# A change to a kernel

A Trainium2 kernel in Tile. Each change is traced through the code before it is run; then its result is given, and at the end why.

## The inputs

From the reference program:

~~~python
kernel_name = 'mk_xattn_seq_d4_seqx_r4_b4bd35'
~~~

The reference program's inputs, by name, type and shape:

~~~text
x: float32 [4, 512, 512]
ctx_2048: float32 [4, 512, 512]
mask_Bx1xSxS2_ff0: float32 [4, 1, 512, 512]
mask_BxS2_ik0: int32 [4, 512]
L0_xattn_Wq: float32 [512, 512]
L0_xattn_bq: float32 [512]
L0_xattn_Wk: float32 [512, 128]
L0_xattn_bk: float32 [128]
L0_xattn_Wv: float32 [512, 128]
L0_xattn_bv: float32 [128]
L0_xattn_Wo: float32 [512, 512]
L0_xattn_bo: float32 [512]
L0_xattn_gamma: float32 [512]
L0_xattn_beta: float32 [512]
L1_xattn_ln1_w: float32 [512]
L1_xattn_ln1_b: float32 [512]
L1_xattn_ln2_w: float32 [512]
L1_xattn_ln2_b: float32 [512]
L1_xattn_maa_x: float32 [512]
L1_xattn_maa_w: float32 [512]
L1_xattn_maa_k: float32 [512]
L1_xattn_maa_v: float32 [512]
L1_xattn_maa_r: float32 [512]
L1_xattn_maa_g: float32 [512]
L1_xattn_maa_w1: float32 [512, 160]
L1_xattn_maa_w2: float32 [5, 32, 512]
L1_xattn_time_decay: float32 [512]
L1_xattn_decay_w1: float32 [512, 64]
L1_xattn_decay_w2: float32 [64, 512]
L1_xattn_faaaa: float32 [32, 16, 1]
L1_xattn_Wr: float32 [512, 512]
L1_xattn_Wk: float32 [512, 512]
L1_xattn_Wv: float32 [512, 512]
L1_xattn_Wg: float32 [512, 512]
L1_xattn_Wo: float32 [512, 512]
L1_xattn_gn_w: float32 [512]
L1_xattn_gn_b: float32 [512]
L1_xattn_fmaa_k: float32 [512]
L1_xattn_fmaa_r: float32 [512]
L1_xattn_fWk: float32 [512, 512]
L1_xattn_fWr: float32 [512, 512]
L1_xattn_fWv: float32 [512, 512]
L2_xattn_ln1_w: float32 [512]
L2_xattn_ln1_b: float32 [512]
L2_xattn_ln2_w: float32 [512]
L2_xattn_ln2_b: float32 [512]
L2_xattn_maa_x: float32 [512]
L2_xattn_maa_w1: float32 [512, 160]
L2_xattn_maa_w2: float32 [5, 32, 512]
L2_xattn_maa_stack: float32 [5, 512]
L2_xattn_time_decay: float32 [512]
L2_xattn_decay_w1: float32 [512, 64]
L2_xattn_decay_w2: float32 [64, 512]
L2_xattn_faaaa: float32 [32, 16]
L2_xattn_Wr: float32 [512, 512]
L2_xattn_Wk: float32 [512, 512]
L2_xattn_Wv: float32 [512, 512]
L2_xattn_Wg: float32 [512, 512]
L2_xattn_Wo: float32 [512, 512]
L2_xattn_gn_w: float32 [512]
L2_xattn_gn_b: float32 [512]
L2_xattn_ffn_maa_k: float32 [512]
L2_xattn_ffn_maa_r: float32 [512]
L2_xattn_ffn_Wk: float32 [512, 512]
L2_xattn_ffn_Wr: float32 [512, 512]
L2_xattn_ffn_Wv: float32 [512, 512]
L3_xattn_q_w: float32 [512, 512]
L3_xattn_q_b: float32 [512]
L3_xattn_kv_w: float32 [512, 1024]
L3_xattn_kv_b: float32 [1024]
L3_xattn_out_w: float32 [512, 512]
L3_xattn_out_b: float32 [512]
L3_xattn_postnorm_w: float32 [512]
L3_xattn_mlp_w1: float32 [512, 2048]
L3_xattn_mlp_b1: float32 [2048]
L3_xattn_mlp_w2: float32 [2048, 512]
L3_xattn_mlp_b2: float32 [512]
~~~

## The kernel

This version passes the check below. Parts that the changes do not touch are left out, as marked.

~~~python
from contextlib import ExitStack
import concourse.bass as bass
import concourse.tile as tile
from concourse import mybir
from concourse._compat import with_exitstack
from concourse.masks import make_identity
F32 = mybir.dt.float32
I32 = mybir.dt.int32
AF = mybir.ActivationFunctionType
ALU = mybir.AluOpType
AX = mybir.AxisListType
PSUM = bass.MemoryType.PSUM
P = 128
B, L, C = 4, 512, 512
KC = C // P
LT = L // P
HS = 16
TS = 256
BUFS = {"mix": 4, "cx": 3}
NW = 4
NVEC = 15
(V_MAAX, V_MAA, V_DECAY, V_LN1W, V_LN1B, V_GNW, V_GNB, V_LN2W, V_LN2B, V_FK, V_FR) = (
# ... lines 23 to 25 left out
def tile_xattn_rwkv_perceiver(ctx: ExitStack, tc: tile.TileContext, t: dict, out: bass.AP):
    nc = tc.nc
    const = ctx.enter_context(tc.tile_pool(name="const", bufs=1))
    xpool = ctx.enter_context(tc.tile_pool(name="xres", bufs=1))
    wpool = ctx.enter_context(tc.tile_pool(name="w", bufs=NW))
    ident = const.tile([P, P], F32, name="ident")
    make_identity(nc, ident)
    mhalf = const.tile([P, TS // 4], F32, name="mhalf")
    nc.gpsimd.memset(mhalf, -0.5)
    def group_mask(n, name):
        g = P // n
        m = const.tile([P, n], F32, name=name)
        nc.gpsimd.memset(m, 1.0)
        nc.gpsimd.affine_select(
            out=m, in_=m, compare_op=ALU.is_ge, fill=0.0, base=0, pattern=[[-g, n]], channel_multiplier=1
        )
        nc.gpsimd.affine_select(
            out=m, in_=m, compare_op=ALU.is_ge, fill=0.0, base=g - 1, pattern=[[g, n]], channel_multiplier=-1
        )
        return m
    mask16 = group_mask(8, "mask16")
    xn = [[xpool.tile([P, C], F32, name=f"x_{b}_{lt}") for lt in range(LT)] for b in range(B)]
    def load_w(src, name):
        w = wpool.tile([P, KC, C], F32, tag="w", name=name)
        nc.sync.dma_start(w, src.rearrange("(k p) n -> p k n", p=P))
        return w
    def row_bcast(pool, src, n, name):
        r = pool.tile([P, n], F32, name=name)
        nc.sync.dma_start(r, src[None, :].to_broadcast([P, n]))
        return r
    def mm(ps, pairs):
        for i, (lhsT, rhs) in enumerate(pairs):
            nc.tensor.matmul(ps, lhsT, rhs, start=(i == 0), stop=(i == len(pairs) - 1))
    def inv_sqrt(pool, var, n, scale, eps, tag):
        r = pool.tile([P, n], F32, tag=tag, name=tag)
        nc.vector.tensor_scalar(r, var, scale, eps, ALU.mult, ALU.add)
        nc.gpsimd.tensor_tensor(r, r, mhalf[:, :n], ALU.pow)
        return r
    def layer_norm(pool, tiles, eps, dst):
        n = len(tiles)
        mv = pool.tile([P, n, 2], F32, tag="ln_mv", name="ln_mv")
        for i, x in enumerate(tiles):
            st = pool.tile([P, 6], F32, tag="ln_st", name="ln_st", bufs=2)
            nc.vector.bn_stats(st, x)
            nc.vector.bn_aggr(mv[:, i, :], st)
        rstd = inv_sqrt(pool, mv[:, :, 1], n, 1.0, eps, "ln_rs")
        for i, x in enumerate(tiles):
            nc.vector.tensor_scalar(dst[i], x, mv[:, i, 0:1], rstd[:, i : i + 1], ALU.subtract, ALU.mult)
    psum = {}
    def psum_tile(shape, name):
        pool, tag = psum["p"]
        return pool.tile(shape, F32, tag=tag, name=name)
    def layer0(ahead, ep):
        NG, NKV, HD = 4, 8, 16
        NR = 4
        with (
            tc.tile_pool(name="l0c", bufs=1) as cp,
            tc.tile_pool(name="l0b", bufs=2) as bp,
            tc.tile_pool(name="l0s", bufs=2) as sp,
            tc.tile_pool(name="l0ps", bufs=7, space=PSUM) as ps_s,
            tc.tile_pool(name="l0po", bufs=1, space=PSUM) as ps_o,
        ):
            wk = cp.tile([P, KC, P], F32, name="wk")
            nc.sync.dma_start(wk, t["L0_Wk"].rearrange("(k p) n -> p k n", p=P))
            bk = cp.tile([P, 1], F32, name="bk")
            nc.sync.dma_start(bk, t["L0_bk"][:, None])
            bq = cp.tile([P, NG], F32, name="bq")
# ... lines 93 to 95 left out
            pm2 = cp.tile([P, 2], F32, name="pm2")
            nc.vector.tensor_reduce(pm2, par, AX.X, ALU.add)
            bkm = cp.tile([P, 2], F32, name="bkm")
            nc.vector.tensor_scalar(bkm, pm2, bk, None, ALU.mult)
            one2 = cp.tile([P, 2], F32, name="one2")
# ... lines 101 to 105 left out
            mxs = cp.tile([P, 2, LT, P], F32, name="mxs")
            nc.gpsimd.memset(mxs, 0.0)
            st = {}
            FIRST, PIECE, TURN, SUMS, LAST = range(5)
            def halves(ps, pairs):
                for i, (lhsT, rhs) in enumerate(pairs):
                    if i == len(pairs) // 2:
                        yield 1, PIECE
                    nc.tensor.matmul(ps, lhsT, rhs, start=(i == 0), stop=(i == len(pairs) - 1))
            def loads(b):
                nonlocal wq, wv, bv
                d = st[b] = {"q": [None] * NG, "nm": [None] * LT, "nmT": [None] * LT, "o2": None}
                cT = d["cT"] = wpool.tile([P, KC, L], F32, tag="w", name="cT")
# ... lines 119 to 122 left out
                xT = d["xT"] = wpool.tile([P, KC, L], F32, tag="w", name="xT")
                nc.sync.dma_start(xT, t["xT"][:, b * L : (b + 1) * L].rearrange("(k p) n -> p k n", p=P))
                if wv is None:
                    wv = cp.tile([P, KC, P], F32, name="wv")
# ... lines 127 to 129 left out
            def mask(b, lt):
                nm = st[b]["nm"][lt] = bp.tile([P, L], F32, tag="nm", name="nm", bufs=5)
                nc.sync.dma_start(nm, t["mask0"][b, 0, lt * P : (lt + 1) * P, :])
            def residual(b):
                nonlocal wo, bo, gamma, beta
                if wo is None:
                    wo = load_w(t["L0_Wo"], "l0_wo")
                    bo = row_bcast(cp, t["L0_bo"], C, "bo")
                    gamma = row_bcast(cp, t["L0_gamma"], C, "gamma")
                    beta = row_bcast(cp, t["L0_beta"], C, "beta")
                for lt in range(LT):
                    nc.sync.dma_start(xn[b][lt], t["x"][b, lt * P : (lt + 1) * P, :])
                st[b]["rows"] = bo, gamma, beta
            def rows_again(b):
                rows = wpool.tile([P, KC, C], F32, tag="w", name="rows")
                for i, n in enumerate(("bo", "gamma", "beta")):
                    nc.sync.dma_start(rows[:, i], t["L0_" + n][None, :].to_broadcast([P, C]))
                st[b]["rows"] = rows[:, 0], rows[:, 1], rows[:, 2]
                st[b]["o3"] = sp.tile([P, LT, KC, P], F32, tag="aT", name="o3s", bufs=5)
            def keys(b):
                d = st[b]
                km = d["km"] = bp.tile([P, 2, L], F32, tag="km", name="km")
                pk = ps_s.tile([P, L], F32, tag="s", name="pk")
                yield from halves(pk, [(wk[:, k, :], d["cT"][:, k, :]) for k in range(KC)])
                for a in range(2):
                    nc.scalar.activation(
                        km[:, a, :], pk, AF.Identity, bias=bkm[:, a : a + 1], scale=pm2[:, a : a + 1]
                    )
            def vals(b):
                d = st[b]
                vp = d["vp"] = bp.tile([P, LT, NKV, 2 * HD], F32, tag="vp", name="vp")
                nc.gpsimd.memset(vp, 0.0)
                nc.gpsimd.memset(vp[:, :, :, HD : HD + 1], 1.0)
                pv = ps_s.tile([P, LT, NKV, HD], F32, tag="s", name="pv")
# ... lines 164 to 174 left out
            def query(b, g):
                d = st[b]
                q = d["q"][g] = bp.tile([P, L], F32, tag="q", name="q", bufs=3)
                pq = ps_s.tile([P, L], F32, tag="s", name="pq")
                yield from halves(pq, [(wq[:, k, g * P : (g + 1) * P], d["xT"][:, k, :]) for k in range(KC)])
                nc.scalar.activation(q, pq, AF.Identity, bias=bq[:, g : g + 1], scale=0.25)
            def maskT(b, s):
                d = st[b]
                pt = ps_s.tile([P, L], F32, tag="s", name="ptm")
                for lt in range(LT):
                    nc.tensor.transpose(pt[:, lt * P : (lt + 1) * P], d["nm"][lt][:, s * P : (s + 1) * P], ident)
                nmT = d["nmT"][s] = bp.tile([P, L], F32, tag="nmT", name="nmT", bufs=5)
                nc.scalar.copy(nmT, pt)
            def scores(u):
# ... lines 189 to 191 left out
                for r in range(NR):
                    rs = slice(32 * r, 32 * r + 32)
                    psc = ps_s.tile([P, L], F32, tag="s", name="psc")
# ... lines 195 to 203 left out
                for r in range(NR):
                    sc = sp.tile([P, L], F32, tag="sc", name="sc", bufs=1)
# ... lines 206 to 209 left out
            def lowered(u):
                b, g, a, _ = u
                d = st[b]
                pt = ps_s.tile([P, LT, P], F32, tag="s", name="pmx")
                for lt in range(LT):
                    nc.tensor.transpose(pt[:, lt, :], mxs[:, a, lt, :], ident)
                q2 = d["q2", a] = sp.tile([P, L], F32, tag="q2", name="q2")
                nc.vector.tensor_tensor(q2, d["q"][g], pt.rearrange("p l q -> p (l q)"), ALU.subtract)
            def turned(u, s, aT):
                b, g, a, _ = u
                d = st[b]
                w = sp.tile([P, NR, L], F32, tag="aT", name="aT", bufs=5)
                aT.append(w)
                nmT = d["nmT"][s]
                n = NR if u == units[-1] else 1
                for r in range(NR):
                    rs = slice(32 * r, 32 * r + 32)
                    pst = ps_s.tile([P, L], F32, tag="s", name="pst")
                    nc.tensor.matmul(
                        pst,
                        d["km"][rs, a, s * P : (s + 1) * P],
                        d["q2", a][rs, :],
                        start=True,
                        stop=True,
                        tile_position=(32 * r, 0),
                    )
                    if r < n:
                        nc.vector.tensor_tensor(w[:, r, :], pst, nmT, ALU.add)
                    else:
                        nc.scalar.copy(w[:, r, :], pst)
                if n < NR:
                    nc.gpsimd.tensor_tensor(
                        w[:, n:, :], w[:, n:, :], nmT[:, None, :].to_broadcast([P, NR - n, L]), ALU.add
                    )
            def weights(s, aT):
                w = aT[s].rearrange("p r l -> p (r l)")
                nc.scalar.activation(w, w, AF.Exp)
            def values(u, aT, po, s):
                b, g, a, _ = u
                for r in range(NR):
                    nc.tensor.matmul(
                        po[32 * r : 32 * r + 32, :],
                        st[b]["vp"][:, s, 2 * r + a, :],
                        aT[s][:, r, :],
                        start=(s == 0),
                        stop=(s == LT - 1),
                        tile_position=(0, 32 * r),
                    )
            def outputs(u, po):
                b, g, a, _ = u
                d = st[b]
                o1 = sp.tile([P, L], F32, tag="o1", name="o1")
                nc.scalar.copy(o1, po)
                yield 1, PIECE
                pn = ps_s.tile([P, LT, NR, 2 * HD], F32, tag="s", name="pn")
# ... lines 265 to 269 left out
                if d["o2"] is None:
                    d["o2"] = [
                        sp.tile([P, NR, 2, NG, HD], F32, tag="o2", name="o2", bufs=2 * LT) for _ in range(LT)
                    ]
                rs = sp.tile([P, LT, NR], F32, tag="rs", name="rs")
# ... lines 275 to 282 left out
            def finish(b, lt):
# ... lines 284 to 288 left out
                pt = ps_s.tile([P, KC, P], F32, tag="s", name="pt2")
                for k in range(KC):
                    nc.tensor.transpose(pt[:, k, :], o2[:, k * P : (k + 1) * P], ident)
                y = st[b]["o3"][:, lt] if final else sp.tile([P, KC, P], F32, tag="o1", name="o3")
                nc.scalar.copy(y, pt)
                yield (1 + lt if final else 2), PIECE
                pp = ps_s.tile([P, C], F32, tag="s", name="pp")
# ... lines 296 to 304 left out
                mv = ep.tile([P, 2, 2], F32, tag="mv_mix", name="ln_mv")[:, 0]
                s6 = ep.tile([P, 6], F32, tag="ln_st", name="ln_st", bufs=4)
# ... lines 307 to 314 left out
            NU = len(units) // B
            todo = {}
            def later(i, ph, f, *args):
                todo.setdefault((i, ph), []).append(lambda: f(*args))
            def spread(i, gen):
                at = next(gen, None)
                if at:
                    later(i + at[0], at[1], spread, i + at[0], gen)
            def piece(i, f, *args):
                later(i, PIECE, lambda: spread(i, f(*args)))
            def values_of(u, aT, s, box):
                if s == 0:
                    box.append(ps_o.tile([P, L], F32, tag="o", name="po"))
                values(u, aT, box[0], s)
            def outputs_of(i, u, box):
                spread(i, outputs(u, box[0]))
# ... lines 331 to 381 left out
    def recurrent(lp, ep):
        NI = 4
        NT = TS // P
        units = [(li, b, hf) for li in (1, 2) for b in range(B) for hf in range(L // TS)]
        orders = {1: "wkvrg", 2: "kwvrg"}
        G = 2 * NI
        TP = TS // 2
        EARLY, SOON, MID, LATE = range(4)
        mp = sp = pvr = pyp = W = A = None
        k32 = group_mask(32, "k32")
        ksel = lp.tile([P, 4, 32], F32, name="ksel")
        nc.vector.tensor_copy(ksel, k32[:, None, :].to_broadcast([P, 4, 32]))
        kself = ksel.rearrange("p a h -> p (a h)")
        g32 = lp.tile([P, 32], F32, name="g32")
        nc.vector.tensor_reduce(g32, ident.rearrange("p (a h) -> p h a", a=4), AX.X, ALU.add)
        gm32 = lp.tile([P, 32], F32, name="gm32")
        nc.vector.tensor_scalar(gm32, g32, 1.0 / HS, None, ALU.mult)
        vsel = lp.tile([P, 32, 4], F32, name="vsel")
        nc.vector.tensor_copy(vsel, g32[:, :, None].to_broadcast([P, 32, 4]))
        vself = vsel.rearrange("p h a -> p (h a)")
        gsel = lp.tile([P, 4, 32], F32, name="gsel")
        nc.vector.tensor_copy(gsel, g32[:, None, :].to_broadcast([P, 4, 32]))
        gself = gsel.rearrange("p a h -> p (a h)")
        gmean = lp.tile([P, P], F32, name="gmean")
        nc.vector.tensor_scalar(gmean, gself, 1.0 / HS, None, ALU.mult)
        rp = lp.tile([P, TS], F32, name="rp")
        nc.gpsimd.memset(rp, 0.0)
        stT = lp.tile([P, KC, B, 2], F32, name="stT")
# ... lines 410 to 412 left out
        def load_small(li):
            n = f"L{li}_"
            d = small[li] = {}
            vec = d["vec"] = lp.tile([P, KC, NVEC], F32, tag="vec", name=n + "vec", bufs=2)
            nc.sync.dma_start(vec, t[n + "vec"].rearrange("(k p) v -> p k v", p=P))
            vk = d["vk"] = lp.tile([P, NI, NVEC], F32, tag="veck", name=n + "veck", bufs=2)
            nc.sync.dma_start(vk, t[n + "vec"].rearrange("(p i) v -> p i v", i=NI))
            u = d["u"] = lp.tile([P, NI], F32, tag="u", name=n + "u", bufs=2)
            nc.sync.dma_start(u, t[n + "u"].rearrange("h (a i) -> (h a) i", i=NI))
            vp = lp.tile([P, NI, NVEC], F32, tag="vecp", name=n + "vecp", bufs=1)
# ... lines 423 to 426 left out
            gn = d["gn"] = lp.tile([P, NI, 2], F32, tag="gnv", name=n + "gn", bufs=2)
            nc.vector.tensor_scalar(gn, vp[:, :, V_GNW : V_GNB + 1], 0.5, None, ALU.mult)
            w1 = d["w1"] = lp.tile([P, KC, 160], F32, tag="w1", name=n + "w1")
            nc.sync.dma_start(w1, t[n + "maa_w1"].rearrange("(k p) n -> p k n", p=P))
            w2 = d["w2"] = lp.tile([P, C], F32, tag="w2", name=n + "w2")
            nc.sync.dma_start(w2, t[n + "maa_w2"][0:4].rearrange("f d c -> (f d) c"))
            dw1 = d["dw1"] = lp.tile([P, KC, 64], F32, tag="dw1", name=n + "dw1")
            nc.sync.dma_start(dw1, t[n + "decay_w1"].rearrange("(k p) n -> p k n", p=P))
            dw2 = d["dw2"] = lp.tile([96, C], F32, tag="dw2", name=n + "dw2")
# ... lines 436 to 439 left out
        def perm(w, i):
            return w.rearrange("p (m i) -> p i m", i=NI)[:, i]
        def flat(a):
            return a.rearrange("p a l -> p (a l)")
        def pairs(a):
            return a.rearrange("p i (m o) -> p i o m", o=2)
        def firsts(a):
            return a[:, :, :TP]
        def seconds(a):
            return a[:, :, TP:]
        def stats(tag, tiles):
            mv = ep.tile([P, NT, 2], F32, tag="mv_" + tag, name="ln_mv")
            for i, x in enumerate(tiles):
                s6 = ep.tile([P, 6], F32, tag="ln_st", name="ln_st", bufs=4)
                nc.vector.bn_stats(s6, x)
                nc.vector.bn_aggr(mv[:, i, :], s6)
            nm = mv[:, :, 0]
            nc.vector.tensor_scalar(nm, nm, -1.0, None, ALU.mult)
            rstd = inv_sqrt(ep, mv[:, :, 1], NT, 1.0, 1e-5, "rs_" + tag)
            nc.gpsimd.tensor_tensor(nm, nm, rstd, ALU.mult)
            return nm, rstd
        def scaled(tag, tiles, nm, rstd):
            if mp:
                z = mp.tile([P, NT, C], F32, tag=tag, name="z", bufs=BUFS[tag])
            else:
                z = wpool.tile([P, 2, NT, C], F32, tag="w", name="z0")[:, 0]
            for i, x in enumerate(tiles):
                nc.scalar.activation(
                    z[:, i], x, AF.Identity, bias=nm[:, i : i + 1], scale=rstd[:, i : i + 1]
                )
            return z
        def turned(z, vec, xa, wi, bi):
            for k in range(0, KC, 2):
                pt = psum_tile([P, 2, NT, P], "ptn")
                for a in range(2):
                    for i in range(NT):
                        nc.tensor.transpose(pt[:, a, i, :], z[:, i, (k + a) * P : (k + a + 1) * P], ident)
                for a in range(2):
                    nc.scalar.activation(
                        xa[:, k + a],
                        pt[:, a].rearrange("p i l -> p (i l)"),
                        AF.Identity,
                        bias=vec[:, k + a, bi : bi + 1],
                        scale=vec[:, k + a, wi : wi + 1],
                    )
        def added(dst, src):
            nc.gpsimd.dma_start(dst, src, accum_op=ALU.add)
        def shift(sx, cur, before):
            nc.gpsimd.tensor_tensor(sx[:, :, 1:], cur[:, :, : TS - 1], cur[:, :, 1:], ALU.subtract)
            nc.gpsimd.tensor_tensor(sx[:, :, 0], before, cur[:, :, 0], ALU.subtract)
        st = {}
        def mixes(q):
            li, b, hf = units[q]
            n = f"L{li}_"
            if li not in small:
                load_small(li)
            c = small[li]
            vec, order = c["vec"], orders[li]
            d = st[q] = {}
            full = [P, NI, TS]
            cur = lp.tile([P, KC, TS], F32, tag="xa", name="xa")
            tiles = xn[b][hf * NT : (hf + 1) * NT]
            nm, rstd = stats("mix", tiles)
            yield -12 if q == 1 else -10, EARLY
            z = scaled("mix", tiles, nm, rstd)
            yield -11 if q == 1 else -9, EARLY
            turned(z, vec, cur, V_LN1W, V_LN1B)
            last = d["last"] = ep.tile([P, KC], F32, tag="last", name="last")
            nc.scalar.copy(last, cur[:, :, TS - 1])
            yield -11 if q == 1 else -9, MID
            if mp:
                sx = mp.tile([P, KC, TS], F32, tag="sx", name="sx", bufs=1)
            else:
                both = wpool.tile([P, 2, KC, TS], F32, tag="w", name="sx0")
                sx, mix = both[:, 0], both[:, 1]
            shift(sx, cur, stT[:, :, b, 1] if hf == 0 else st[q - 1]["last"])
            yield (-10, EARLY) if q == 1 else (-9, LATE)
            if mp:
                mix = mp.tile([P, KC, TS], F32, tag="mix", name="mixx", bufs=BUFS["mix"])
            for k in range(KC):
                nc.vector.scalar_tensor_tensor(
                    mix[:, k], sx[:, k], vec[:, k, V_MAAX : V_MAAX + 1], cur[:, k], ALU.mult, ALU.add
                )
            yield (-10, MID) if q == 1 else (-8, EARLY)
            th = lp.tile([P, 2, TS], F32, tag="th", name="th")
            pm = psum_tile([P, TS], "pm")
            mm(pm, [(c["w1"][:, k, :P], mix[:, k, :]) for k in range(KC)])
            nc.scalar.activation(th[:, 0, :], pm, AF.Tanh)
            pm = psum_tile([P, TS], "pm")
            for k in range(KC):
                nc.tensor.matmul(
                    pm[64:96],
                    c["w1"][:, k, P:],
                    mix[:, k, :],
                    start=(k == 0),
                    stop=(k == KC - 1),
                    tile_position=(0, 64),
                )
            nc.scalar.activation(th[64:96, 1, :], pm[64:96], AF.Tanh)
            ms = {}
            def second(pair):
                for x in pair:
                    ms[x] = mp.tile([P, KC, TS], F32, tag="mix", name="mix_" + x, bufs=BUFS["mix"])
                for k in range(0, KC, 2):
                    pms = {x: psum_tile([P, 2, TS], "pmm") for x in pair}
                    for a in range(2):
                        for x in pair:
                            f = order.index(x)
                            r, w = (32 * f, c["w2"]) if f < 4 else (64, c["dw2"])
                            nc.tensor.matmul(
                                pms[x][:, a, :],
                                w[r : r + 32, (k + a) * P : (k + a + 1) * P],
                                th[r : r + 32, f // 4, :],
                                start=True,
                                stop=True,
                                tile_position=(r, 0),
                            )
                    for x in pair:
                        i = V_MAA + order.index(x)
                        for a in range(2):
                            nc.scalar.activation(
                                ms[x][:, k + a, :], pms[x][:, a, :], AF.Identity, bias=vec[:, k + a, i : i + 1]
                            )
            def mixed(pair):
                for x in pair:
                    nc.vector.tensor_tensor(ms[x], ms[x], sx, ALU.mult)
                    if q:
                        added(ms[x], cur)
                    else:
                        nc.vector.tensor_tensor(ms[x], ms[x], cur, ALU.add)
            def product(x):
                dst = d[x] = mp.tile(full, F32, tag="o_" + x, name="o_" + x, bufs=1 if x == "v" else 2)
                dst4 = dst.rearrange("p i (o m) -> p i o m", o=2)
                wx = load_w(t[n + "W" + x], n + "w" + x)
                for i in range(0, NI, 2):
                    pm = psum_tile([P, 2, TS], "pm")
                    for a in range(2):
                        if x in "kr":
                            mm(pm[:, a, :], [(perm(wx[:, k], i + a), ms[x][:, k, :]) for k in range(KC)])
                            continue
                        for k in range(KC):
                            for j in range(4):
                                nc.tensor.matmul(
                                    pm[32 * j : 32 * j + 32, a, :],
                                    wx[:, k].rearrange("p (h j i) -> p j i h", j=4, i=NI)[:, j, i + a],
                                    ms[x][:, k, :],
                                    start=(k == 0),
                                    stop=(k == KC - 1),
                                    tile_position=(0, 32 * j),
                                )
                    if x == "g":
                        nc.scalar.activation(dst[:, i : i + 2, :], pm, AF.Tanh, scale=0.5)
                        gates.append((flat(dst[:, i : i + 2, :]), flat(pm)))
                        continue
                    pm4 = pairs(pm)
                    nc.scalar.copy(dst4[:, i : i + 2], pm4)
                    if x == "r":
                        for a in range(2):
                            nc.scalar.activation(
                                ruk[:, i + a, :].rearrange("p (o m) -> p o m", o=2),
                                pm4[:, a],
                                AF.Copy,
                                scale=c["u"][:, i + a : i + a + 1],
                            )
            gates = []
            def gated():
                for dst, pm in gates:
                    nc.vector.scalar_tensor_tensor(dst, dst, 1.0, pm, ALU.add, ALU.mult)
            yield (-7, EARLY) if q == 1 else (-8, LATE)
            second("wk")
            yield -7, MID if q == 1 else EARLY
            second("vr")
            yield -7, LATE
            mixed("wk")
            yield -6, LATE
            if hf == 0:
                S = d["S"] = sp.tile([P, NI, HS], F32, tag="S", name="S")
                nc.sync.dma_start(
                    S.rearrange("p s t -> p (s t)"),
                    t["ctx"][b, 2 : 2 + HS, :].rearrange("s (q f) -> (s q) f", f=NI * HS),
                )
            pm = psum_tile([P, TS], "pm")
            mm(pm[:64], [(c["dw1"][:, k], ms["w"][:, k, :]) for k in range(KC)])
            td = sp.tile([64, TS], F32, tag="td", name="td", bufs=1)
            nc.scalar.activation(td, pm[:64], AF.Tanh)
            mixed("vr")
            yield -5, EARLY
            w = d["w"] = mp.tile(full, F32, tag="o_w", name="o_w", bufs=1)
            mg = ms["g"] = mp.tile([P, KC, TS], F32, tag="mix", name="mix_g", bufs=BUFS["mix"])
            ig = V_MAA + order.index("g")
            for i in range(0, NI, 2):
                pm, pmg = psum_tile([P, 2, TS], "pm"), psum_tile([P, 2, TS], "pmm")
                for a in range(2):
                    nc.tensor.matmul(
                        pm[:, a, :], perm(c["dw2"][:64], i + a), td, start=True, stop=True, tile_position=(0, 0)
                    )
                    nc.tensor.matmul(
                        pmg[:, a, :],
                        c["dw2"][64:96, (i + a) * P : (i + a + 1) * P],
                        th[64:96, 1, :],
                        start=True,
                        stop=True,
                        tile_position=(64, 0),
                    )
                for a in range(2):
                    nc.scalar.activation(
                        w[:, i + a, :].rearrange("p (o m) -> p o m", o=2),
                        pairs(pm)[:, a],
                        AF.Exp,
                        bias=c["vk"][:, i + a, V_DECAY : V_DECAY + 1],
                    )
                for a in range(2):
                    nc.scalar.activation(mg[:, i + a, :], pmg[:, a, :], AF.Identity, bias=vec[:, i + a, ig : ig + 1])
            nc.scalar.activation(w, w, AF.Exp, scale=-1.0)
            yield -5, MID
            product("k")
            yield -4, MID
            if q > 0:
                product("v")
            else:
                ruk = mp.tile(full, F32, tag="mix", name="ruk", bufs=BUFS["mix"])
                product("r")
            yield -4, LATE
            mixed("g")
            yield -3, MID
            if q > 0:
                ruk = mp.tile(full, F32, tag="mix", name="ruk", bufs=BUFS["mix"])
                product("r")
            else:
                product("v")
                repeated(0, 0)
            yield -2, EARLY
            k, r = d["k"], d["r"]
            nc.gpsimd.tensor_tensor(ruk, ruk, k, ALU.mult)
            rk = mp.tile([P, NI, TP], F32, tag="rk", name="rk", bufs=1)
            nc.vector.tensor_tensor(rk, seconds(r), firsts(k), ALU.mult)
            D = d["D"] = mp.tile([P, NI, TP], F32, tag="D", name="D", bufs=1)
            nc.vector.tensor_tensor(D, firsts(w), seconds(w), ALU.mult)
            nc.vector.tensor_tensor(seconds(r), seconds(r), firsts(w), ALU.mult)
            if q > 0:
                yield -2, MID
                product("g")
            yield -2, LATE
            nc.vector.tensor_tensor(firsts(k), firsts(k), seconds(w), ALU.mult)
            if q > 0:
                gated()
            yield 0, EARLY
            pm = psum_tile([P, TS + TP], "al")
            mm(pm[:, :TS], [(kself, ruk[:, i, :]) for i in range(NI)])
            mm(pm[:, TS:], [(kself, rk[:, i, :]) for i in range(NI)])
            al = sp.tile([P, TS], F32, tag="al", name="al", bufs=1)
            nc.scalar.copy(al, pm[:, :TS])
            yield 0, SOON
            nc.vector.tensor_tensor(
                rk, firsts(d["v"]), pm[:, None, TS:].to_broadcast([P, NI, TP]), ALU.mult
            )
            yield 0, LATE
            y = d["y"] = mp.tile(full, F32, tag="y", name="y")
            nc.gpsimd.tensor_tensor(y, d["v"], al[:, None, :].to_broadcast(full), ALU.mult)
            nc.gpsimd.tensor_tensor(seconds(y), seconds(y), rk, ALU.add)
            if q == 0:
                product("g")
                yield 1, LATE
                gated()
        vrs = {}
        def repeated(q, e):
            vr = vrs[q, e] = pvr.tile([P, 4, 2, TS], F32, tag="vr", name="vr")
            v = st[q]["v"]
            for a in range(4):
                rs = slice(32 * a, 32 * a + 32)
                nc.tensor.matmul(
                    vr[:, a].rearrange("p f l -> p (f l)"),
                    vself[rs],
                    flat(v[rs, 2 * e : 2 * e + 2, :]),
                    start=True,
                    stop=True,
                    tile_position=(32 * a, 0),
                )
        kvs, ys = {}, {}
        def begun(g):
            q, e, i = place(g)
            d = st[q]
            if units[q][2]:
                d["S"] = st[q - 1]["S"]
            kv = kvs[g] = mp.tile([P, 8, TP + 1], F32, tag="kv", name="kv")
            for half, dst in ((seconds, kv), (firsts, A)):
                nc.vector.tensor_tensor(
                    dst[:, :, 1:],
                    half(vrs[q, e].rearrange("p q f l -> p (q f) l")),
                    half(d["k"][:, i : i + 1, :]).to_broadcast([P, 8, TP]),
                    ALU.mult,
                )
            nc.vector.tensor_copy(quarters(kv)[:, :, :, 0], states(q)[:, i, e])
            if g == 0:
                nc.vector.tensor_tensor(flat(kv), flat(kv), flat(A), ALU.add)
            else:
                added(flat(kv), flat(A))
            nc.scalar.copy(W[g % 2][:, :, 1:], d["D"][:, i : i + 1, :].to_broadcast([P, 8, TP]))
        def place(g):
            q, j = divmod(g, G)
            return q, j // NI, j % NI
        def quarters(kv):
            return kv.rearrange("p (q f) l -> p q f l", f=2)
        def states(q):
            return st[q]["S"].rearrange("p i (q e f) -> p i e q f", e=2, f=2)
        def scan(g):
            q, e, i = place(g)
            d = st[q]
            kv = kvs.pop(g)
            nc.vector.tensor_tensor_scan(flat(kv), flat(W[g % 2]), flat(kv), 0.0, ALU.mult, ALU.add)
            if units[q][2] == 0:
                nc.vector.tensor_copy(states(q)[:, i, e], quarters(kv)[:, :, :, TP])
            for h in range(2):
                y = ys[g, h] = mp.tile([P, 4, 2, TP], F32, tag="ry", name="ry", bufs=4)
                nc.vector.tensor_tensor(
                    y,
                    kv[:, 4 * h : 4 * h + 4, None, :TP].to_broadcast([P, 4, 2, TP]),
                    d["r"][:, i].rearrange("p (o m) -> p o m", o=2)[:, None].to_broadcast([P, 4, 2, TP]),
                    ALU.mult,
                )
        def summed(g):
            q, e, i = place(g)
            d = st[q]
            if i == 0:
                d["py"] = pyp.tile([P, 2, TS], F32, tag="y", name="py")
            for a in range(4):
                nc.tensor.matmul(
                    d["py"][32 * a : 32 * a + 32],
                    k32,
                    ys[g, a // 2][:, 2 * (a % 2) : 2 * (a % 2) + 2].rearrange("p v o m -> p v (o m)"),
                    start=(i == 0),
                    stop=(i == NI - 1),
                    tile_position=(0, 32 * a),
                )
            del ys[g, 0], ys[g, 1]
        def taken(g):
            q, e, i = place(g)
            ye = st[q]["y"][:, 2 * e : 2 * e + 2, :]
            nc.vector.tensor_tensor(ye, st[q]["py"], ye, ALU.add)
        def outputs(q):
            li, b, hf = units[q]
            n = f"L{li}_"
            c, d = small[li], st[q]
            y = d["y"]
            NQ = TS // 4
            full = [P, NI, TS]
            mean = sp.tile([P, TS], F32, tag="mean", name="mean", bufs=1)
            nc.gpsimd.tensor_tensor(mean, y[:, 0, :], y[:, 1, :], ALU.add)
            yield 8, LATE
            for i in range(2, NI):
                nc.gpsimd.tensor_tensor(mean, mean, y[:, i, :], ALU.add)
            yield 9, EARLY
            pm = psum_tile([P, TS], "pmean")
            mm(pm, [(gmean, mean)])
            nc.scalar.copy(mean, pm)
            yield 9, LATE
            nc.vector.tensor_tensor(y, y, mean[:, None, :].to_broadcast(full), ALU.subtract)
            yield 10, EARLY
            sq = mp.tile(full, F32, tag="cx", name="sq", bufs=BUFS["cx"])
            nc.scalar.activation(sq, y, AF.Square)
            yield 10, SOON
            var = psum_tile([P, NQ], "var")
            for i in range(NI):
                for a in range(4):
                    nc.tensor.matmul(
                        var[32 * a : 32 * a + 32],
                        gm32,
                        sq[:, i, NQ * a : NQ * a + NQ],
                        start=(i == 0),
                        stop=(i == NI - 1),
                        tile_position=(0, 32 * a),
                    )
            yield 10, LATE
            rstd = sp.tile([P, NQ], F32, tag="gn_rs", name="gn_rs")
            nc.vector.tensor_scalar(rstd, var, 1.0, 1e-5, ALU.mult, ALU.add)
            yield 11, EARLY
            nc.gpsimd.tensor_tensor(rstd, rstd, mhalf[:, :NQ], ALU.pow)
            yield 12, LATE
            for a in range(4):
                rs = slice(32 * a, 32 * a + 32)
                nc.scalar.copy(rp[rs, NQ * a : NQ * a + NQ], rstd[rs])
            yield 13, EARLY
            pm = psum_tile([P, TS], "pbc")
            mm(pm, [(gself, rp)])
            bc = sp.tile([P, TS], F32, tag="mean", name="bc", bufs=1)
            nc.scalar.copy(bc, pm)
            yield 13, LATE
            nc.vector.tensor_tensor(y, y, bc[:, None, :].to_broadcast(full), ALU.mult)
            yield 14, EARLY
            yg = mp.tile(full, F32, tag="cx", name="yg", bufs=BUFS["cx"])
            for i in range(NI):
                nc.scalar.activation(
                    yg[:, i].rearrange("p (m o) -> p o m", o=2),
                    y[:, i].rearrange("p (o m) -> p o m", o=2),
                    AF.Identity,
                    bias=c["gn"][:, i, 1:2],
                    scale=c["gn"][:, i, 0:1],
                )
            nc.gpsimd.tensor_tensor(yg, yg, d["g"], ALU.mult)
            yield 15, MID
            wo = wpool.tile([P, NI, C], F32, tag="w", name=n + "wo")
            for a in range(4):
                nc.sync.dma_start(
                    wo[32 * a : 32 * a + 32], t[n + "Wo"].rearrange("(h a i) n -> a h i n", a=4, i=NI)[a]
                )
            pms = []
            for lt in range(NT):
                pm = psum_tile([P, C], "pm")
                mm(pm, [(yg[:, i, lt * P : (lt + 1) * P], wo[:, i, :]) for i in range(NI)])
                pms.append(pm)
            yield 15, LATE
            for lt in range(NT):
                x = xn[b][hf * NT + lt]
                nc.vector.tensor_tensor(x, pms[lt], x, ALU.add)
        def channels(q):
            li, b, hf = units[q]
            n = f"L{li}_"
            vec, d = small[li]["vec"], st[q]
            xs = xn[b][hf * NT : (hf + 1) * NT]
            nm, rstd = stats("cx", xs)
            yield 21, EARLY
            z = scaled("cx", xs, nm, rstd)
            yield 22, EARLY
            cur = mp.tile([P, KC, TS], F32, tag="xc", name="xc", bufs=1)
            turned(z, vec, cur, V_LN2W, V_LN2B)
            last = d["lastc"] = sp.tile([P, KC], F32, tag="lastc", name="lastc")
            nc.scalar.copy(last, cur[:, :, TS - 1])
            yield 22, MID
            sx = mp.tile([P, KC, TS], F32, tag="sxc", name="sxc", bufs=1)
            shift(sx, cur, stT[:, :, b, 0] if hf == 0 else st[q - 1]["lastc"])
            def shifted(name, i):
                dst = mp.tile([P, KC, TS], F32, tag="cx", name=name, bufs=BUFS["cx"])
                for k in range(KC):
                    nc.scalar.activation(dst[:, k], sx[:, k], AF.Copy, scale=vec[:, k, i : i + 1])
                added(dst, cur)
                return dst
            yield 23, EARLY
            xk = shifted("xk", V_FK)
            yield 23, LATE
            xr = shifted("xr", V_FR)
            yield 24, MID
            kk = mp.tile([P, KC, TS], F32, tag="cx", name="kk", bufs=BUFS["cx"])
            fk = load_w(t[n + "fWk"], n + "fk")
            for m in range(0, KC, 2):
                pm = psum_tile([P, 2, TS], "pm")
                for a in range(2):
                    mm(pm[:, a, :], [(fk[:, k, (m + a) * P : (m + a + 1) * P], xk[:, k, :]) for k in range(KC)])
                nc.scalar.activation(kk[:, m : m + 2, :], pm, AF.Relu)
                nc.scalar.activation(kk[:, m : m + 2, :], kk[:, m : m + 2, :], AF.Square, scale=0.5**0.5)
            yield 25, MID
            fr = load_w(t[n + "fWr"], n + "fr")
            rr = flat(xr).rearrange("p (i c) -> p i c", i=NT)
            prs = []
            for lt in range(NT):
                pr = psum_tile([P, C], "pr")
                mm(pr, [(xr[:, k, lt * P : (lt + 1) * P], fr[:, k, :]) for k in range(KC)])
                prs.append(pr)
            for lt in range(NT):
                nc.scalar.activation(rr[:, lt], prs[lt], AF.Tanh, scale=0.5)
            yield 26, MID
            fv = load_w(t[n + "fWv"], n + "fv")
            pvs = []
            for lt in range(NT):
                ls = slice(lt * P, (lt + 1) * P)
                pv = psum_tile([P, C], "pv")
                mm(pv, [(kk[:, k, ls], fv[:, k, :]) for k in range(KC)])
                pvs.append(pv)
            yield 27, EARLY
            for lt in range(NT):
                nc.vector.scalar_tensor_tensor(rr[:, lt], rr[:, lt], 1.0, pvs[lt], ALU.add, ALU.mult)
            yield 27, LATE
            for lt in range(NT):
                added(xs[lt], rr[:, lt])
        first = mixes(0)
        for _ in range(6):
            at = next(first)
            yield
        steps = {}
        def follow(q, at, gen):
            g, ph = at
            steps.setdefault((G * q + g, ph), []).append((q, gen))
        follow(0, at, first)
        for q in range(len(units)):
            if q > 0:
                follow(q, (-13 if q == 1 else -11, LATE), mixes(q))
            follow(q, (6, LATE), outputs(q))
            follow(q, (19, LATE), channels(q))
        end = G * len(units)
        with (
            tc.tile_pool(name="rm", bufs=2) as mp,
            tc.tile_pool(name="rs", bufs=2) as sp,
            tc.tile_pool(name="rpv", bufs=1, space=PSUM) as pvr,
            tc.tile_pool(name="rpy", bufs=1, space=PSUM) as pyp,
            tc.tile_pool(name="rpp", bufs=3, space=PSUM) as pp,
        ):
            psum["p"] = pp, "p"
            W = [mp.tile([P, 8, TP + 1], F32, tag=f"W{i}", name=f"W{i}", bufs=1) for i in range(2)]
            A = mp.tile([P, 8, TP + 1], F32, tag="A", name="A", bufs=1)
            for z in (*W, A):
                nc.gpsimd.memset(z[:, :, 0:1], 0.0)
            for g in range(at[0], end + 28):
                if 0 < g <= end:
                    summed(g - 1)
                if -1 <= g < end - 1:
                    begun(g + 1)
                if 0 <= g < end:
                    scan(g)
                if 0 < g < end - 2 and g % NI == NI - 2:
                    repeated(*place(g + 2)[:2])
                for ph in (EARLY, SOON, MID, LATE):
                    for q, gen in steps.pop((g, ph), ()):
                        at = next(gen, None)
                        if at:
                            follow(q, at, gen)
                    if ph == MID and 0 < g <= end and g % NI == 0:
                        taken(g - 1)
    def layer3():
        NH, HD, N = 16, 32, 2 * L
        NB = N // P
        NR = 4
        T2 = 2 * P
        with (
            tc.tile_pool(name="l3c", bufs=1) as cp,
            tc.tile_pool(name="l3b", bufs=1) as bp,
            tc.tile_pool(name="l3s", bufs=2) as sp,
            tc.tile_pool(name="l3ps", bufs=7, space=PSUM) as ps_s,
            tc.tile_pool(name="l3po", bufs=1, space=PSUM) as ps_o,
        ):
            cols = cp.tile([P, KC, 3], F32, name="cols3")
            nc.sync.dma_start(cols, t["L3_cols"].rearrange("(k p) v -> p k v", p=P))
            nc.vector.tensor_scalar(cols[:, :, 0], cols[:, :, 0], -1.0 / HD, None, ALU.mult)
            vb = row_bcast(cp, t["L3_vb"], C, "vb")
            ones = cp.tile([P, 32], F32, name="ones")
            nc.gpsimd.memset(ones, 1.0)
            zeros = cp.tile([P, L], F32, name="zeros")
            nc.gpsimd.memset(zeros, 0.0)
            ob = row_bcast(cp, t["L3_ob"], C, "ob")
            b1 = cp.tile([P, 4 * KC], F32, name="b1")
            nc.sync.dma_start(b1, t["L3_b1"])
            b2 = row_bcast(cp, t["L3_b2"], C, "b2")
            st = [{} for _ in range(B)]
            def begin(b):
                d = st[b]
                cT = d["cT"] = bp.tile([P, KC, L], F32, tag="cT", name="cT")
                nc.sync.dma_start(cT, t["ctxT"][:, b * L : (b + 1) * L].rearrange("(k p) n -> p k n", p=P))
                mi = sp.tile([P, L], I32, tag="sc", name="mi")
                nc.sync.dma_start(mi, t["mask3"][b : b + 1, :].to_broadcast([P, L]))
                nm = bp.tile([P, L], F32, tag="nm", name="nm", bufs=2)
                nc.vector.tensor_scalar(nm, mi, 0.0, 1e30, ALU.is_equal, ALU.mult)
                d["nm"] = nm, zeros
                mci = bp.tile([P, LT], I32, tag="mci", name="mci", bufs=2)
                nc.sync.dma_start(mci, t["mask3"][b].rearrange("(s p) -> p s", p=P))
                mc = d["mc"] = bp.tile([P, LT], F32, tag="mc", name="mc", bufs=2)
                nc.vector.tensor_scalar(mc, mci, 0.0, -1e30, ALU.is_equal, ALU.mult)
                xT = d["xT"] = bp.tile([P, KC, L], F32, tag="xT", name="xT")
                for k in range(KC):
                    pt = ps_s.tile([P, L], F32, tag="s", name="ptx")
                    for i in range(LT):
                        nc.tensor.transpose(pt[:, i * P : (i + 1) * P], xn[b][i][:, k * P : (k + 1) * P], ident)
                    nc.scalar.copy(xT[:, k, :], pt)
                    if k % 2:
                        yield
            def prep(b, m):
                d = st[b]
                ms = slice(m * P, (m + 1) * P)
                w3 = {}
                for x in "qkv":
                    w3[x] = bp.tile([P, KC, P], F32, tag="w3" + x, name="w3" + x)
                    nc.sync.dma_start(w3[x], t["L3_W" + x][:, ms].rearrange("(k p) n -> p k n", p=P))
                q = d["q", m] = bp.tile([P, L], F32, tag="q", name="q", bufs=3)
                pm = ps_s.tile([P, L], F32, tag="s", name="pq")
                mm(pm, [(w3["q"][:, k, :], d["xT"][:, k, :]) for k in range(KC)])
                nc.scalar.activation(q, pm, AF.Identity, bias=cols[:, m, 0:1], scale=-1.0 / HD)
                yield
                kT = d["k", m] = bp.tile([P, 2, L], F32, tag="kT", name="kT", bufs=3)
                v = d["v", m] = bp.tile([P, NB, P], F32, tag="v", name="v", bufs=3)
                for a, src in enumerate((d["cT"], d["xT"])):
                    pm = ps_s.tile([P, L], F32, tag="s", name="pk")
                    mm(pm, [(w3["k"][:, k, :], src[:, k, :]) for k in range(KC)])
                    nc.scalar.activation(kT[:, a, :], pm, AF.Identity, bias=cols[:, m, 1:2])
                    yield
                    pm = ps_s.tile([P, LT, P], F32, tag="s", name="pv")
                    for j in range(LT):
                        mm(pm[:, j, :], [(src[:, k, j * P : (j + 1) * P], w3["v"][:, k, :]) for k in range(KC)])
                    nc.vector.tensor_tensor(
                        v[:, a * LT : (a + 1) * LT, :],
                        pm,
                        vb[:, None, ms].to_broadcast([P, LT, P]),
                        ALU.add,
                    )
                    yield
            def row_scores(lhsT, rhs, name):
                ps = []
                for r in range(NR):
                    rs = slice(32 * r, 32 * r + 32)
                    psc = ps_s.tile([P, L], F32, tag="s", name=name)
                    nc.tensor.matmul(psc, lhsT[rs], rhs[rs], start=True, stop=True, tile_position=(32 * r, 0))
                    ps.append(psc)
                return ps
            def least(u, lt, a):
                b, m = u
                d = st[b]
                if (lt, a) == (0, 0):
                    d["mx", m] = sp.tile([P, 2, LT, NR], F32, tag="mx", name="mx", bufs=2)
                mx = d["mx", m]
                ps = row_scores(d["q", m][:, lt * P : (lt + 1) * P], d["k", m][:, a, :], "psc")
                for r in range(NR):
                    sc = sp.tile([P, L], F32, tag="sc", name="sc", bufs=2)
                    nc.vector.tensor_tensor_reduce(
                        sc,
# ... lines 1050 to 1057 left out
            def spread(u):
                b, m = u
                d = st[b]
                mb = d["mb"] = sp.tile([P, NR, L], F32, tag="mb", name="mb", bufs=1)
                for r in range(NR):
                    pb = ps_s.tile([P, L], F32, tag="s", name="pb")
                    for lt in range(LT):
                        nc.tensor.transpose(
                            pb[:, lt * P : (lt + 1) * P], d["mx", m][:, 1, lt, r : r + 1].to_broadcast([P, P]), ident
                        )
                    nc.scalar.copy(mb[:, r, :], pb)
            def turned(u, s):
                b, m = u
                d = st[b]
                ps = row_scores(d["k", m][:, s // LT, s % LT * P : (s % LT + 1) * P], d["q", m], "pst")
                w = d["w", s] = sp.tile([P, NR, L], F32, tag="aT", name="aT", bufs=3)
                for r in range(NR):
                    nc.vector.tensor_tensor(w[:, r, :], ps[r], d["mb"][:, r, :], ALU.subtract)
                wf = w.rearrange("p r l -> p (r l)")
                if s < LT:
                    nc.scalar.activation(wf, wf, AF.Exp, bias=d["mc"][:, s : s + 1], scale=-1.0)
                else:
                    nc.scalar.activation(wf, wf, AF.Exp, scale=-1.0)
                if s == 1:
                    acc = d["acc", m] = sp.tile([P, NR, L], F32, tag="acc", name="acc", bufs=1)
                    nc.gpsimd.tensor_tensor(acc, d["w", 0], w, ALU.add)
                elif s > 1:
                    nc.gpsimd.tensor_tensor(d["acc", m], d["acc", m], w, ALU.add)
            def columns(po, lhsT, rhs, **kw):
                for r in range(NR):
                    nc.tensor.matmul(
                        po[32 * r : 32 * r + 32, :], lhsT(r), rhs[:, r, :], tile_position=(0, 32 * r), **kw
                    )
            def values(u, s):
                b, m = u
                d = st[b]
                if s == 0:
                    d["po"] = ps_o.tile([P, L], F32, tag="o", name="po")
# ... lines 1096 to 1099 left out
                if s == NB - 1:
                    if "y" not in d:
                        d["y"] = bp.tile([P, KC, L], F32, tag="y", name="y")
                    nc.scalar.copy(d["y"][:, m, :], d["po"])
            def counted(u):
                b, m = u
                d = st[b]
                pn = ps_s.tile([P, L], F32, tag="s", name="pn")
                columns(pn, lambda r: ones, d["acc", m], start=True, stop=True)
                rs = d["rs", m] = sp.tile([P, L], F32, tag="sc", name="rs")
                nc.vector.reciprocal(rs, pn)
            def divided(u):
                b, m = u
                d = st[b]
                y = d["y"][:, m, :]
                nc.vector.tensor_tensor(y, y, d["rs", m], ALU.mult)
            def finish(b):
# ... lines 1117 to 1120 left out
                for lt in range(LT):
                    pm = ps_s.tile([P, C], F32, tag="s", name="pout")
                    mm(pm, [(y[:, k, lt * P : (lt + 1) * P], wo[:, k, :]) for k in range(KC)])
                    x = xn[b][lt]
                    ao = sp.tile([P, C], F32, tag="ao", name="ao", bufs=4)
                    nc.vector.tensor_tensor(ao, pm, ob, ALU.add)
                    nc.vector.tensor_tensor(ao, ao, x, ALU.add)
                    sq = sp.tile([P, C], F32, tag="sc", name="sq")
                    ss = sp.tile([P, 1], F32, tag="ss", name="ss")
# ... lines 1130 to 1135 left out
                for h in range(L // T2):
                    nT = bp.tile([P, KC, T2], F32, tag="nT", name="nT", bufs=2)
                    for k in range(0, KC, 2):
                        pt = ps_s.tile([P, 2, 2, P], F32, tag="s", name="ptn")
# ... lines 1140 to 1154 left out
                for h in range(L // T2):
                    nT = nTs[h]
                    for j in range(4):
                        m1 = load_w(t["L3_W1"][:, j * C : (j + 1) * C], f"l3_m1_{j}")
                        hT = bp.tile([P, KC, T2], F32, tag="hT", name="hT", bufs=2)
                        for m in range(0, KC, 2):
                            pm = ps_s.tile([P, 2, T2], F32, tag="s", name="ph")
# ... lines 1162 to 1170 left out
                        for i in range(2):
                            lt = 2 * h + i
                            pm = ps_s.tile([P, C], F32, tag="s", name="po2")
# ... lines 1174 to 1178 left out
            def chain(*gens):
                for x in gens:
                    yield from x
            def piece(*gens):
                return any(next(x, NB) is None for x in gens)
            units = [(b, m) for b in range(B) for m in range(KC)]
            NU = NB * len(units)
            def behind(i):
                if i < NU - NB * (KC - 1) + 2:
                    return 38 * ((1 - i) % (NB * KC)) // (NB * KC)
                return sum(0.75 if j < NU - NB else 1.35 if j < NU else 2 for j in range(i + 1, NU + NB))
            LAG = 2
# ... lines 1191 to 1234 left out
    E = mybir.EngineType
    with (
        tc.manual_schedule(engines={E.PE, E.DVE, E.Activation, E.Pool}),
        tc.tile_pool(name="rl", bufs=1) as lp,
        tc.tile_pool(name="rt", bufs=2) as ep,
# ... lines 1240 to 1287 left out
def kernel(**inputs):
# ... lines 1289 to 1293 left out
    for name, a in _layout({k: np.asarray(v) for k, v in inputs.items()}).items():
        arrays[f"in_{name}"] = a
        aps[name] = nc.dram_tensor(f"in_{name}", a.shape, mybir.dt.from_np(a.dtype), kind="ExternalInput").ap()
    out = nc.dram_tensor("out", (B, L, C), F32, kind="ExternalOutput").ap()
# ... lines 1298 to 1302 left out
~~~

## The check

Each version is built for the chip and then run in the instruction-level simulator with its race detector on. The run must end, and the outputs must be finite and agree with the reference within bounds. A version can fail by a data race, a semaphore race, a deadlock, NaN or inf, wrong values, a read of memory that it has not written, or a refusal by the build. The simulator fills memory that was never written with NaN and refuses most reads of bytes that still belong to an earlier tile. Tile gives a tile its slot at its first write; tiles of one tag take their slots in the order in which the code first writes them, while other ready work may be reordered; a deadlock over slots is found when the kernel is built.

## Change 1, to the kernel above

~~~diff
--- before.py
+++ after.py
@@ -669,6 +669,8 @@
                 product("v")
                 repeated(0, 0)
             yield -2, EARLY
+            if q > 0:
+                product("g")
             k, r = d["k"], d["r"]
             nc.gpsimd.tensor_tensor(ruk, ruk, k, ALU.mult)
             rk = mp.tile([P, NI, TP], F32, tag="rk", name="rk", bufs=1)
@@ -676,10 +678,7 @@
             D = d["D"] = mp.tile([P, NI, TP], F32, tag="D", name="D", bufs=1)
             nc.vector.tensor_tensor(D, firsts(w), seconds(w), ALU.mult)
             nc.vector.tensor_tensor(seconds(r), seconds(r), firsts(w), ALU.mult)
-            if q > 0:
-                yield -2, MID
-                product("g")
-            yield -2, LATE
+            yield -2, SOON
             nc.vector.tensor_tensor(firsts(k), firsts(k), seconds(w), ALU.mult)
             if q > 0:
                 gated()
@@ -859,12 +858,12 @@
             nm, rstd = stats("cx", xs)
             yield 21, EARLY
             z = scaled("cx", xs, nm, rstd)
-            yield 22, EARLY
+            yield 22, MID
             cur = mp.tile([P, KC, TS], F32, tag="xc", name="xc", bufs=1)
             turned(z, vec, cur, V_LN2W, V_LN2B)
             last = d["lastc"] = sp.tile([P, KC], F32, tag="lastc", name="lastc")
             nc.scalar.copy(last, cur[:, :, TS - 1])
-            yield 22, MID
+            yield 22, LATE
             sx = mp.tile([P, KC, TS], F32, tag="sxc", name="sxc", bufs=1)
             shift(sx, cur, stT[:, :, b, 0] if hf == 0 else st[q - 1]["lastc"])
             def shifted(name, i):
~~~

### Trace

1. The diff, hunk by hunk.
 - Hunk 1: for `q > 0`, `product("g")` runs right after `yield -2, EARLY`. It touches tag `o_g` (`bufs=2`), a weight slot of `w`, and two PSUM tiles of tag `p` (`bufs=3`).
 - Hunk 2: the old `yield -2, MID` / `product("g")` goes, and `yield -2, LATE` becomes `yield -2, SOON` in front of `firsts(k)` and `gated()`.
 - Hunk 3: in `channels`, `turned` moves from 22 EARLY to 22 MID, and `shift` into `sxc` moves from 22 MID to 22 LATE.

2. Could a new yield name a key already popped? `for ph in (EARLY, SOON, MID, LATE)` pops `(g, ph)`. mixes goes -2 EARLY, -2 SOON, 0 EARLY; channels goes 21 EARLY, 22 MID, 22 LATE, 23 EARLY. Each key lies later than the one that yields it, so no generator is lost.

3. PSUM tag `p`, three slots. `gates.append((flat(dst...), flat(pm)))` keeps two tiles live from -2 EARLY until `gated()` at -2 SOON. With G = 8, step 8q-2 also carries mixes(q+1) at -10 EARLY, outputs(q-2) at 14 EARLY and channels(q-3) at 22. The first is `scaled` and the second is activations plus a Pool multiply; neither calls `psum_tile`. `turned`, which takes two tiles, now sits at 22 MID, after `gated()`. PSUM closes: two held, none else asked for in the interval.

4. Operands of `product("g")`. `ms["g"]` is completed by `mixed("g")` at -4 LATE, before -2 EARLY. `gated()` reads `dst` and `pm` after both are written. The DVE lines for `rk`, `D` and `seconds(r)` do not touch them. No unwritten read here.

5. Slots of `o_g`. `dst = d[x] = mp.tile(full, F32, tag="o_" + x, ..., bufs=1 if x == "v" else 2)` gives g two slots. g0 is written in `if q == 0: product("g")` at step 0 LATE. g1 is written at step 8-2 = 6 EARLY, in the free slot. g2 is written at 16-2 = 14 EARLY and needs the slot of g0.
 The last reader of g0 is in outputs(0): after `yield 14, EARLY`, `nc.gpsimd.tensor_tensor(yg, yg, d["g"], ALU.mult)`, also step 14 EARLY. Formerly g2 came at 14 MID, after every EARLY entry. Which of the two comes first now?

6. The order inside the list of key (14, EARLY) is the order of `steps.setdefault(...).append(...)`. mixes(2) is appended when its previous stage, `yield -3, MID`, runs: step 13 MID. outputs(0) is appended when its previous stage, `yield 13, LATE`, runs: step 13 LATE. MID precedes LATE, so mixes(2) stands ahead of outputs(0). Step 14 EARLY therefore issues `product("g")` for q = 2 first and the reader of g0 afterwards.

7. Following the waits. ACT issues `nc.scalar.activation(dst[:, i : i + 2, :], pm, AF.Tanh, scale=0.5)` for g2. This is the tile's first write, so it needs a slot: g1 is live (read at 8+14 = 22) and g0 is live until the Pool multiply of outputs(0). That multiply needs `yg`, which ACT fills with `nc.scalar.activation(yg[:, i]..., AF.Identity, ...)`, written after the tanh. Is ACT free to run these first? `tc.manual_schedule(engines={E.PE, E.DVE, E.Activation, E.Pool})` lists Activation, which indicates that the code's order is kept, and the Trainium skill states a strict FIFO for ScalarE. The cycle is: tanh(g2) waits for release of g0, release waits for Pool multiply, multiply waits for the ACT writes of `yg`, and those stand behind tanh(g2). Nothing breaks it.

8. The same pattern repeats for each later q: mixes(q) appended at 8q-3 MID, outputs(q-2) at 8q-3 LATE. Step 14 is the first instance; q = 1 escapes through the free second slot.

9. Hunk 3, remaining. `z` (tag `cx`) lives slightly longer, to 22 MID. The next `cx` tile from channels of that unit is `xk` at 23 EARLY, still after `turned`. `yg` at 14 EARLY falls in the same step ahead of 22 MID; it shares `cx`, with three slots, with, among others, `z` and `sq`, whose last reader is the `var` matmul at 10 SOON, four steps earlier. `sxc` is written at 22 LATE and read at 23 EARLY; its previous readers ended at 8 steps before plus 23 LATE, which is earlier. `lastc` is still written before the next unit's shift. Nothing fails here.

10. Weighing. PSUM pressure was handled by moving `turned`; the `o_g` rotation was not. The third g tile claims a slot whose last reader is issued after it and depends on the same in-order engine. This holds on every schedule that keeps ACT's order, and no race or wrong value is met earlier. The forecast is a deadlock over slots, found at build.

Verdict before the run: it deadlocks (chance of passing: 5 in 100).

### Result

The version deadlocked.

~~~text
DeadlockException: Deadlock detected!
Tile L2_w1_10645 (needed by I-10646, InstDMACopy from kernel.py::430) is waiting for a slot of tag 'w1' of pool 'rl' (bufs=1); all of that tag's slots are held by L1_w1_1609.
Tile L2_w2_10647 (needed by I-10648, InstDMACopy from kernel.py::432) is waiting for a slot of tag 'w2' of pool 'rl' (bufs=1); all of that tag's slots are held by L1_w2_1611.
Tile L2_dw1_10649 (needed by I-10650, InstDMACopy from kernel.py::434) is waiting for a slot of tag 'dw1' of pool 'rl' (bufs=1); all of that tag's slots are held by L1_dw1_1613.
Tile L2_dw2_10651 (needed by I-10652, InstDMACopy from kernel.py::436) is waiting for a slot of tag 'dw2' of pool 'rl' (bufs=1); all of that tag's slots are held by L1_dw2_1615.
Tile S_9737 (needed by I-9738, InstDMACopy from kernel.py::617) is waiting for a slot of tag 'S' (without tag= or offset=, a tile's tag is its name) of pool 'rs' (bufs=2); all of that tag's slots are held by S_7215, S_8423.
Tile o_g_7467 (needed by I-7503, InstActivation from kernel.py::591) is waiting for a slot of tag 'o_g' (without tag= or offset=, a tile's tag is its name) of pool 'rm' (bufs=2); all of that tag's slots are held by o_g_6536, o_g_6937.
Tile L1_wg_8040 (needed by I-8041, InstDMACopy from kernel.py::50) is waiting for a slot of tag 'w' of pool 'w' (bufs=4); all of that tag's slots are held by L1_wk_7824, L1_wo_7589, L1_wr_7978, L1_wv_7875.
If the tiles on a line above must be live at the same time, raise bufs= for their tag or give some of them another tag.
  line 1297, in kernel: with tile.TileContext(nc) as tc:
~~~

## Trying a fix

Steps 5 to 7 found this fault: `o_g_7467`, the third g tile, waits at `I-7503` while `o_g_6536` and `o_g_6937` hold both `o_g` slots. A repair must issue outputs' Pool read ahead of `product("g")`; a `-3, LATE` stop requeues mixes behind outputs, without extra memory.

~~~diff
--- before.py
+++ after.py
@@ -669,4 +669,6 @@
                 product("v")
                 repeated(0, 0)
+            if q > 0:
+                yield -3, LATE
             yield -2, EARLY
             if q > 0:
~~~

At 8q-3 LATE, outputs(q-2) was queued at EARLY and mixes(q) at MID, so outputs enters the next EARLY list first. Its `yg` writes and Pool multiply then precede the g tanh. The new order also puts `scaled` of mixes(q+1) first; its `mix` slot was freed by earlier products. PSUM still holds two g tiles until SOON. The remaining risk is a second slot wait that the first deadlock hid. Chance of passing: 88 in 100.

The patched version passed the check.

The run confirms that queueing mixes behind outputs ends the slot cycle in the build; the patched version was not run on a chip. The try's "must" is too strong for the cycle alone: a third `o_g` slot would also break this cycle, if SBUF had room for it, but that was not run. The patch cures the fault for the check and keeps `product("g")` at -2 EARLY. It gives up the place ahead of that list's other entries: `scaled` of mixes(q+1) and, from q = 2 on, the `yg` writes and Pool multiply of outputs(q-2) now come first. No run tested the `channels` moves alone.

## Why change 1 failed

The rule comes from the code: under a kept engine order, a tile's first write must not stand ahead of work on the same engine that the release of its slot needs. With `bufs=2` for `o_g`, the order within one phase's list decides this. Before the change, `yield -2, MID` protected these lines, because it put `product("g")` behind each EARLY entry of its step.

On a chip. The build stops while the instructions are being ordered, so no program exists and nothing reaches a chip.

The trace in hindsight. The forecast was right. Step 6 decided it, with the append order 13 MID before 13 LATE, and step 7 closed the cycle. The recounts hold: 8-2 = 6, 16-2 = 14, 8+14 = 22, and 10 SOON is four steps before 14. Step 7 inferred from `tc.manual_schedule` that ACT keeps code order; the blocked activation in the message bears this out. The patched version keeps the two gate tiles from -2 EARLY to -2 SOON and keeps the `channels` moves. Its pass agrees with steps 3 and 9 for the build and the simulator, though neither was tested alone.

To carry over. When a stage is moved to an earlier phase under a kept engine order, find the last reader of the tile whose slot its new tile takes. If both now share one step and phase, work out their order from when each was appended to the list.
